# Rework of the kernel's tail: product order, layernorm engine and piecewise output stores for the last pair of row blocks

A Trainium2 kernel in Tile, reviewed for correctness before it was run.

## The reference

~~~python
import numpy as np
import jax
import jax.numpy as jnp
def _softmax(x, axis=-1):
    return jax.nn.softmax(x, axis=axis)
def _gelu(x):
    return jax.nn.gelu(x, approximate=True)
def _silu(x):
    return jax.nn.silu(x)
def _sigmoid(x):
    return jax.nn.sigmoid(x)
def _layernorm(x, axis=-1, eps=1e-05):
    m = jnp.mean(x, axis=axis, keepdims=True)
    v = jnp.var(x, axis=axis, keepdims=True)
    return (x - m) / jnp.sqrt(v + eps)
def _scatter_add(tgt, idx, src, axis=0):
    return tgt.at[idx].add(src)
def _segment_sum(src, seg, n):
    return jax.ops.segment_sum(src, seg, n)
kernel_name = 'mk_seq_postln_d1_jaxref_r8_eced0c'
def setup_inputs(seed: int=0):
    np.random.seed(seed)
    _w = jnp.asarray
    def _L0_attn_setup():
        import jax, jax.numpy as jnp
        import numpy as np
        import math
        B, S, DM = (1, 256, 512)
        H, HKV, HD = (32, 8, 128)
        EPS = 1e-06
        NEG_INF = -1e+30
        def _alibi_slopes(n_heads: int) -> np.ndarray:
            start = 2 ** (-2 ** (-(math.log2(n_heads) - 3)))
            return np.array([start * start ** i for i in range(n_heads)], dtype=np.float32)
        def _rmsnorm(t, w):
            tf = t.astype(jnp.float32)
            inv = jax.lax.rsqrt(jnp.mean(tf * tf, axis=-1, keepdims=True) + EPS)
            return (tf * inv * w).astype(t.dtype)
        key = jax.random.key(seed)
        ks = jax.random.split(key, 5)
        std = 0.02
        return {'x': jax.random.normal(ks[0], (B, S, DM), dtype=jnp.float32), 'Wq': jax.random.normal(ks[1], (H * HD, DM), dtype=jnp.float32) * std, 'Wk': jax.random.normal(ks[2], (HKV * HD, DM), dtype=jnp.float32) * std, 'Wv': jax.random.normal(ks[3], (HKV * HD, DM), dtype=jnp.float32) * std, 'Wo': jax.random.normal(ks[4], (H * HD, DM), dtype=jnp.float32).T * (std / math.sqrt(2 * 32)), 'q_norm_w': jnp.ones((HD,), dtype=jnp.float32), 'k_norm_w': jnp.ones((HD,), dtype=jnp.float32)}
    _L0_attn_in = _L0_attn_setup()
    def _L0_ffn_setup():
        import jax, jax.numpy as jnp
        import numpy as np
        D_MODEL = 512
        D_FF = 1376
        def _dequant_linear(x, w_int, scale):
            return jnp.einsum('bsd,fd->bsf', x, w_int.astype(x.dtype)) * scale
        key = jax.random.key(seed)
        ks = jax.random.split(key, 7)
        x = jax.random.normal(ks[0], (2, 256, D_MODEL), dtype=jnp.float32)
        gate_w = jax.random.randint(ks[1], (D_FF, D_MODEL), -127, 127, dtype=jnp.int32)
        up_w = jax.random.randint(ks[2], (D_FF, D_MODEL), -127, 127, dtype=jnp.int32)
        down_w = jax.random.randint(ks[3], (D_MODEL, D_FF), -127, 127, dtype=jnp.int32)
        gate_s = jax.random.uniform(ks[4], (D_FF,), dtype=jnp.float32) * 0.01 + 0.001
        up_s = jax.random.uniform(ks[5], (D_FF,), dtype=jnp.float32) * 0.01 + 0.001
        down_s = jax.random.uniform(ks[6], (D_MODEL,), dtype=jnp.float32) * 0.01 + 0.001
        return {'x': x, 'gate_w': gate_w, 'gate_s': gate_s, 'up_w': up_w, 'up_s': up_s, 'down_w': down_w, 'down_s': down_s}
    _L0_ffn_in = _L0_ffn_setup()
    _d = {'L0_attn_x': _L0_attn_in['x'], 'L0_attn_Wq': _L0_attn_in['Wq'], 'L0_attn_Wk': _L0_attn_in['Wk'], 'L0_attn_Wv': _L0_attn_in['Wv'], 'L0_attn_Wo': _L0_attn_in['Wo'], 'L0_attn_q_norm_w': _L0_attn_in['q_norm_w'], 'L0_attn_k_norm_w': _L0_attn_in['k_norm_w'], 'L0_ffn_gate_w': _L0_ffn_in['gate_w'], 'L0_ffn_gate_s': _L0_ffn_in['gate_s'], 'L0_ffn_up_w': _L0_ffn_in['up_w'], 'L0_ffn_up_s': _L0_ffn_in['up_s'], 'L0_ffn_down_w': _L0_ffn_in['down_w'], 'L0_ffn_down_s': _L0_ffn_in['down_s']}
    _x0 = _d['L0_attn_x']
    _d['L0_attn_x'] = jax.random.normal(jax.random.fold_in(jax.random.key(seed), 1), (2, 512, 512), dtype=_x0.dtype)
    del _x0
    return _d
def reference(L0_attn_x, L0_attn_Wq, L0_attn_Wk, L0_attn_Wv, L0_attn_Wo, L0_attn_q_norm_w, L0_attn_k_norm_w, L0_ffn_gate_w, L0_ffn_gate_s, L0_ffn_up_w, L0_ffn_up_s, L0_ffn_down_w, L0_ffn_down_s):
    def _L0_attn_ref(x, Wq, Wk, Wv, Wo, q_norm_w, k_norm_w):
        import jax, jax.numpy as jnp
        import numpy as np
        import math
        B, S, DM = (1, 256, 512)
        H, HKV, HD = (32, 8, 128)
        EPS = 1e-06
        NEG_INF = -1e+30
        def _alibi_slopes(n_heads: int) -> np.ndarray:
            start = 2 ** (-2 ** (-(math.log2(n_heads) - 3)))
            return np.array([start * start ** i for i in range(n_heads)], dtype=np.float32)
        def _rmsnorm(t, w):
            tf = t.astype(jnp.float32)
            inv = jax.lax.rsqrt(jnp.mean(tf * tf, axis=-1, keepdims=True) + EPS)
            return (tf * inv * w).astype(t.dtype)
        b, s, _ = x.shape
        G = H // HKV
        q = (x @ Wq.T).reshape(b, s, H, HD).transpose(0, 2, 1, 3)
        k = (x @ Wk.T).reshape(b, s, HKV, HD).transpose(0, 2, 1, 3)
        v = (x @ Wv.T).reshape(b, s, HKV, HD).transpose(0, 2, 1, 3)
        q = _rmsnorm(q, q_norm_w)
        k = _rmsnorm(k, k_norm_w)
        qg = q.reshape(b, HKV, G, s, HD)
        scores = jnp.einsum('bkgqd,bksd->bkgqs', qg, k) / math.sqrt(HD)
        slopes = jnp.asarray(_alibi_slopes(H)).reshape(HKV, G)
        pos = jnp.arange(s, dtype=jnp.float32)
        rel = pos[None, :] - pos[:, None]
        bias = jnp.where(rel > 0, NEG_INF, slopes[:, :, None, None] * rel)
        attn = jax.nn.softmax(scores + bias[None], axis=-1)
        out = jnp.einsum('bkgqs,bksd->bkgqd', attn, v)
        out = out.reshape(b, H, s, HD).transpose(0, 2, 1, 3).reshape(b, s, H * HD)
        return out @ Wo.T
    def _L0_ffn_ref(x, gate_w, gate_s, up_w, up_s, down_w, down_s):
        import jax, jax.numpy as jnp
        import numpy as np
        D_MODEL = 512
        D_FF = 1376
        def _dequant_linear(x, w_int, scale):
            return jnp.einsum('bsd,fd->bsf', x, w_int.astype(x.dtype)) * scale
        gate = jax.nn.silu(_dequant_linear(x, gate_w, gate_s))
        up = _dequant_linear(x, up_w, up_s)
        h = gate * up
        return _dequant_linear(h, down_w, down_s)
    x = L0_attn_x
    x = _layernorm(x + _L0_attn_ref(x, L0_attn_Wq, L0_attn_Wk, L0_attn_Wv, L0_attn_Wo, L0_attn_q_norm_w, L0_attn_k_norm_w), axis=-1)
    x = _layernorm(x + _L0_ffn_ref(x, L0_ffn_gate_w, L0_ffn_gate_s, L0_ffn_up_w, L0_ffn_up_s, L0_ffn_down_w, L0_ffn_down_s), axis=-1)
    return x
_drawn_inputs = setup_inputs
def setup_inputs(seed=0):
    import zlib
    import numpy as np
    out = dict(_drawn_inputs(seed))
    spreads = {'L0_attn_q_norm_w': (1.0, 0.2), 'L0_attn_k_norm_w': (1.0, 0.2)}
    factors = {}
    for name, (base, spread) in spreads.items():
        noise = np.random.default_rng([zlib.crc32(name.encode()), seed]).standard_normal(out[name].shape)
        drawn = base * np.exp(spread * noise) if base else spread * noise
        out[name] = jnp.asarray(drawn.astype(out[name].dtype))
    for name, factor in factors.items():
        out[name] = (out[name] * factor).astype(out[name].dtype)
    return out
~~~

## The kernel before

This version passed the check below.

Parts that the change does not touch are left out, as marked.

~~~python
import math
from contextlib import ExitStack
import concourse.bass as bass
import concourse.tile as tile
from concourse import mybir
from concourse.bass import ts
from concourse.masks import make_identity
from concourse._compat import with_exitstack
F32 = mybir.dt.float32
I32 = mybir.dt.int32
AF = mybir.ActivationFunctionType
ALU = mybir.AluOpType
AX = mybir.AxisListType
ENG = mybir.EngineType
P = 128
B, S, DM = 2, 512, 512
H, HKV, HD = 32, 8, 128
G = H // HKV
DFF = 1376
T = B * S
NT = T // P
NTB = S // P
NK = DM // P
NF = -(-DFF // P)
FL = DFF - (NF - 1) * P
KF = (NF - 1) // 2
Q = 32
NQ = P // Q
W3 = 3 * HD
WO = DM // 2
NTH = S // 2
H2 = P // 2
RMS_EPS = 1e-6
LN_EPS = 1e-5
NEG_INF = -1e30
MAX_INIT = 3e38
EARLY = 4
_START = 2 ** (-(2 ** (-(math.log2(H) - 3))))
SLOPES = [_START * _START**i for i in range(H)]
def pe(n):
    return max(0.14, n / 600)
TR = 0.107
# ... lines 43 to 50 left out
LAG = {"PE": 0.22, "DVE": 0.1, "ACT": 0.12, "POOL": 0.2, "SP": 0.1, "ACTQ": 0.1, "NONE": 0.0}
TABLE = 1.28
class Ring:
# ... lines 54 to 70 left out
    def take(self, b):
        k = self.room()[1]
        self.slots[k] = b
        b.tile = self.pool.tile(self.shape, self.dtype, tag=f"{self.name}{k}", name=b.name, bufs=1)
# ... lines 75 to 81 left out
class Work:
    def __init__(self):
        self.ops = []
        self.wrote, self.read = {}, {}
    def add(self, costs, prio, fn, reads=(), writes=(), after=(), table=None, lag=0.0, port=False):
        op = {
            "costs": costs,
# ... lines 89 to 232 left out
):
    nc = tc.nc
    PSUM = bass.MemoryType.PSUM
# ... lines 236 to 238 left out
    W = Work()
    vec = {"DVE": nc.vector, "POOL": nc.gpsimd}
    stages = {k: ctx.enter_context(ExitStack()) for k in ("all", "qkv", "att", "up", "down")}
    def open_pool(stage, name, bufs=1, side="left", space=None, **kw):
        if space is not None:
            kw["space"] = space
        return stages[stage].enter_context(tc.tile_pool(name=name, bufs=bufs, side=side, **kw))
# ... lines 246 to 303 left out
    A = lambda buf: (buf, 0)
# ... lines 305 to 307 left out
    NP = len(pairs)
    NU = len(units)
    first_pair = {}
    for p, (g, b, i) in enumerate(pairs):
        first_pair.setdefault(g, p)
    def load(mb, prio, fn, writes, reads=(), queue="SP", after=()):
        engine = {"SP": nc.sync, "ACTQ": nc.scalar}[queue]
        W.add({queue: mb / 0.3}, prio, lambda e: fn(engine), reads, writes, after)
    w_qkv, w_o = {}, {}
    def load_qkv(g, prio):
# ... lines 318 to 320 left out
        for kc in range(NK):
            at = prio + 0.01 * kc
            def queries(ns, kc=kc, at=at, queue="SP"):
                load(
                    0.13 * len(ns),
# ... lines 326 to 331 left out
                )
            def other(n, kc=kc, at=at, queue="ACTQ"):
                load(
                    0.066,
# ... lines 336 to 342 left out
            if g == 0 and kc == 0:
                queries((0,))
                load_x(0, kc, 0, at, "ACTQ", 2)
                other(0, queue="SP")
                queries((1,), queue="ACTQ")
                other(1, queue="SP")
            else:
                queries((0, 1))
                if g == 0:
                    load_x(0, kc, 0, at, "ACTQ")
                    other(0)
                    other(1)
        if g > 0:
            for n, other in enumerate((wkt, wvt)):
                load(
                    0.26,
                    prio + 0.05,
                    lambda q, n=n, other=other: q.dma_start(
                        w[:, :, n, 2 * HD :],
                        other[:, ts(g, HD)].rearrange("(kc p) c -> p kc c", p=P),
                    ),
                    [(w, ("kv", n, kc)) for kc in range(NK)],
                )
    def load_x(b, kc, q, prio, queue="SP", parts=1):
        n = NTH // parts
        for k in range(parts):
            c0 = q * NTH + k * n
            load(
                0.13 / parts,
                prio + 0.0001 * k,
                lambda e, c0=c0: e.dma_start(
                    xT[b][:, kc, c0 : c0 + n], xt[ts(kc, P), b * S + c0 : b * S + c0 + n]
                ),
                [(xT[b], (kc, c0 // P + m)) for m in range(n // P)],
                queue=queue,
            )
    def x_keys(b, kcs, blocks):
# ... lines 380 to 383 left out
    def load_o(g, prio):
        wo = Buf(r_wo, f"wo_{g}")
        w_o[g] = wo
        load(
            1.05,
            prio,
            lambda q: q.dma_start(wo.tile, wot[ts(g, G * HD), :].rearrange("(h p) c -> p h c", p=P)),
            [A(wo)],
        )
    def start(e):
        make_identity(nc, ident.tile)
        nc.gpsimd.memset(nhalf.tile, -0.5)
    W.add({"POOL": 0.7}, -9.0, start, (), [A(ident), A(nhalf)])
    def idle(e):
        for k in range(14):
            nc.tensor.transpose(warm[:, ts(k % 4, P)], ident.tile, ident.tile)
    warm = Buf(r_pt, "warm")
    W.add({"PE": 2.9}, -9.0, idle, [A(ident)], [A(warm)])
    load_qkv(0, -9.0)
    load(0.01, -8.9, lambda q: q.dma_start(qw.tile, qnw), [A(qw)])
    load(0.01, -8.9, lambda q: q.dma_start(kw.tile, knw), [A(kw)])
    W.add(
        {"DVE": 0.2},
        -5.0,
        lambda e: nc.vector.tensor_scalar_mul(qw.tile, qw.tile, 1.0 / math.sqrt(HD)),
        [A(qw)],
        [A(qw)],
# ... lines 411 to 414 left out
    load_o(0, -8.4)
    load(
        2.1,
        -8.3,
        lambda q: q.dma_start(y.tile, x.rearrange("(t p) c -> p t c", p=P)),
        [(y, (t, n)) for t in range(NT) for n in range(2)],
    )
    def make_rel(h):
        nc.gpsimd.iota(
            rel[ts(h, Q), :],
            pattern=[[1, S]],
            base=-(S - Q),
            channel_multiplier=-1,
            allow_small_or_imprecise_dtypes=True,
        )
        nc.gpsimd.affine_select(
            out=rel[ts(h, Q), :],
            in_=rel[ts(h, Q), :],
            compare_op=ALU.is_ge,
            fill=NEG_INF,
# ... lines 435 to 438 left out
    for h in range(G):
        W.add({"POOL": 1.2}, -4.0 + 0.1 * h, lambda e, h=h: make_rel(h), (), [(rel, h)])
    for i in range(NTB):
        W.add(
            {"DVE": 0.1 + 0.00085 * NQ * (i + 1) * P},
            -8.0 + i,
            lambda e, i=i: nc.vector.memset(pr_of[i].tile, 0.0),
            (),
            [(pr_of[i], a) for a in range(NQ)] + [(pr_of[i], ("x", a)) for a in range(2)],
# ... lines 448 to 450 left out
    def make_bias(g, prio):
        bg = Buf(r_bias, f"bias_{g}")
        bias[g] = bg
        for h in range(G):
            W.add(
                {"POOL": 0.65},
                prio,
                lambda e, h=h: nc.gpsimd.tensor_scalar(
                    bg[ts(h, Q), :], rel[ts(h, Q), :], SLOPES[g * G + h], 1.0, ALU.mult, ALU.mult
                ),
                [(rel, h)],
                [(bg, h)],
                lead,
            )
    def rsqrt(dst, src, n, prio, dst_keys, src_keys):
        W.add(
            {"POOL": 0.4 + 0.157 * n},
            prio,
            lambda e: nc.gpsimd.tensor_tensor(
                dst(), src(), nhalf[:, :n], ALU.pow
            ),
            src_keys + [A(nhalf)],
            dst_keys,
        )
    def tensor(n, prio, dst, a, b, alu, reads, writes, who=("DVE", "POOL"), sbuf=None, after=()):
        cost = {"DVE": dve(n), "POOL": pool_tt(n)}
        W.add(
            {e: cost[e] for e in who},
            prio,
            lambda e: vec[e].tensor_tensor(dst(), a(), b(), alu),
            reads,
            writes,
            after,
            port=len(who) > 1 if sbuf is None else sbuf,
        )
    def sums_a(n, prio, s, a, s_key, a_keys, **kw):
        add, sub = ALU.add, ALU.subtract
        k = a_keys
        f = lambda r, c: (lambda: a(r, c))
        g = lambda j: (lambda: s(j))
        tensor(n, prio, g(0), f(1, 0), f(1, 1), add, k(1, 0) + k(1, 1), [s_key(0)], **kw)
        tensor(n, prio, g(2), f(0, 0), f(1, 0), sub, k(0, 0) + k(1, 0), [s_key(2)], **kw)
        tensor(n, prio, g(1), g(0), f(0, 0), sub, [s_key(0)] + k(0, 0), [s_key(1)], **kw)
        tensor(n, prio, g(3), f(0, 1), g(1), sub, k(0, 1) + [s_key(1)], [s_key(3)], **kw)
    def sums_b(n, prio, t, b, t_key, b_keys, **kw):
        sub = ALU.subtract
        k = b_keys
        f = lambda r, c: (lambda: b(r, c))
        g = lambda j: (lambda: t(j))
        tensor(n, prio, g(0), f(0, 1), f(0, 0), sub, k(0, 1) + k(0, 0), [t_key(0)], **kw)
        tensor(n, prio, g(1), f(1, 1), g(0), sub, k(1, 1) + [t_key(0)], [t_key(1)], **kw)
        tensor(n, prio, g(2), f(1, 1), f(0, 1), sub, k(1, 1) + k(0, 1), [t_key(2)], **kw)
        tensor(n, prio, g(3), f(1, 0), g(1), sub, k(1, 0) + [t_key(1)], [t_key(3)], **kw)
    PLAN = [
        (1, "a", (0, 0), (0, 0), True),
        (2, "c", (0, 1), (1, 0), True),
        (6, "a", 1, 1, False),
        (7, "a", 2, 2, False),
        (4, "a", (1, 1), 3, False),
        (5, "b", 0, 0, True),
        (3, "b", 3, (1, 1), False),
    ]
    def seven(prio, a, b, rows, width, depth, name, done, homes=(r_f, r_f, r_f)):
        banks = {k: Buf(home, f"p{k}_{name}") for k, home in zip("abc", homes)}
        def product(which, k, fa, fb, fresh):
            bank = banks[k]
            def mm(e):
                for c in range(depth):
                    nc.tensor.matmul(
                        bank[:rows, :width],
                        lhsT=a(fa, c),
                        rhs=b(fb, c),
                        start=(fresh and c == 0),
                        stop=(c == depth - 1),
                        skip_group_check=True,
                    )
            reads = a.keys(fa) + b.keys(fb) + ([] if fresh else [A(bank)])
            W.add({"PE": depth * pe(width)}, prio, mm, reads, [A(bank)])
        for which, k, fa, fb, fresh in PLAN:
            product(which, k, fa, fb, fresh)
            done(which, banks[k])
    class Factor:
        def __init__(self, ap, keys):
            self.ap, self.keys = ap, keys
        def __call__(self, f, c):
            return self.ap(f, c)
    def sums_x(b, q, prio, after=()):
        def blocks(r, k):
            return xT[b].tile.rearrange("p kc (q r c) -> p kc q r c", q=2, r=2)[
                :, 2 * k : 2 * k + 2, q, r, :
            ]
        sums_a(
            2 * P,
            prio,
            lambda j: sx[b][:, j, :, q * P : (q + 1) * P],
            blocks,
            lambda j: (sx[b], (j, q)),
            lambda r, k: x_keys(b, (2 * k, 2 * k + 1), (2 * q + r,)),
            after=after,
        )
    t_q, t_o = {}, {}
    def sums_q(g, prio):
        t = Buf(r_tq, f"tq_{g}_{len(W.ops)}")
        t_q[g] = t
        w = w_qkv[g]
        sums_b(
            2 * W3,
            prio,
            lambda j: t[:, j],
            lambda r, n: w[:, 2 * r : 2 * r + 2, n, :],
            lambda j: (t, j),
            lambda r, n: w_keys(g, (2 * r, 2 * r + 1), (n,)),
        )
    def sums_o(g, prio, after):
        t = Buf(r_to, f"to_{g}_{len(W.ops)}")
        t_o[g] = t
        w = w_o[g]
        sums_b(
            2 * WO,
            prio,
            lambda j: t[:, j],
            lambda r, n: w[:, 2 * r : 2 * r + 2, n * WO : (n + 1) * WO],
            lambda j: (t, j),
            lambda r, n: [A(w)],
            after=after,
        )
    c_of, qTs, kTs, vs, v2s, prTs, aTs = {}, {}, {}, {}, {}, {}, {}
    def copy_op(n, prio, dst, src, reads, writes, who=("ACT", "DVE")):
        def fn(e):
            if e == "ACT":
                nc.scalar.copy(dst(), src())
            else:
                vec[e].tensor_copy(dst(), src())
        cost = {"ACT": act(n), "DVE": dve(n), "POOL": 0.18 + 0.00086 * n}
        W.add({e: cost[e] for e in who}, prio, fn, reads, writes)
    def project_plain(p, prio):
# ... lines 587 to 590 left out
        banks = {}
        for (r, n), rg in zip([(0, 0), (0, 1), (1, 0), (1, 1)], (r_f, r_f, r_f, r_po)):
            banks[r, n] = Buf(rg, f"pp_{r}_{n}")
        for kc in range(NK):
            for (r, n), bank in banks.items():
                def mm(e, r=r, n=n, kc=kc, bank=bank):
                    nc.tensor.matmul(
                        bank[:, :W3],
                        lhsT=xT[b][:, kc, ts(i + r, P)],
                        rhs=w[:, kc, n, :],
                        start=(kc == 0),
                        stop=(kc == NK - 1),
                    )
                reads = x_keys(b, (kc,), (i + r,)) + w_keys(g, (kc,), (n,)) + ([A(bank)] if kc else [])
                W.add({"PE": pe(W3)}, prio + 0.01 * kc + 0.004 * r, mm, reads, [A(bank)])
        for (r, n), bank in banks.items():
# ... lines 607 to 614 left out
    def project(p, prio):
# ... lines 616 to 629 left out
        def add(r, n, bank):
# ... lines 631 to 640 left out
            )
        def done(which, bank):
            if which == 1:
                copy(0, 0, bank)
            elif which == 2:
                add(0, 0, bank)
            elif which == 6:
                copy(0, 1, bank)
            elif which == 7:
                copy(1, 1, bank)
            elif which == 5:
                add(1, 1, bank)
            elif which == 4:
                copy(1, 0, bank)
            else:
                add(0, 1, bank)
        def a_ap(f, ch):
            if isinstance(f, tuple):
                return xT[b][:, 2 * f[1] + ch, ts(i + f[0], P)]
            return sx[b][:, f, ch, (i // 2) * P : (i // 2 + 1) * P]
        def a_keys(f):
            if isinstance(f, tuple):
                return x_keys(b, (2 * f[1], 2 * f[1] + 1), (i + f[0],))
            return [(sx[b], (f, i // 2))]
        def b_ap(f, ch):
            if isinstance(f, tuple):
                return w[:, 2 * f[0] + ch, f[1], :]
            return t[:, f, ch, :]
        def b_keys(f):
            if isinstance(f, tuple):
                return w_keys(g, (2 * f[0], 2 * f[0] + 1), (f[1],))
            return [(t, f)]
        seven(prio, Factor(a_ap, a_keys), Factor(b_ap, b_keys), P, W3, 2, f"q{p}", done)
    def heads(p, prio):
        g, b, i = pairs[p]
# ... lines 676 to 683 left out
        for r in range(2):
# ... lines 685 to 692 left out
            )
        for rs in ((0,), (1,)) if p == 0 else ((0, 1),):
            lo, hi = rs[0], rs[-1] + 1
            n = len(rs) * (G + 1)
            cut = lambda t, lo=lo, hi=hi: t[:, lo:hi]
            keys = lambda t, rs=rs: [(t, r) for r in rs]
            W.add(
                {"DVE": 0.15 + 0.135 * n},
# ... lines 701 to 791 left out
    def scores(u, prio):
# ... lines 793 to 851 left out
        for a in range(NQ):
            w = i * P + (a + 1) * Q
            pieces = [(0, w, pr, 0, [(pr, a)])]
            if i % 2 == 0 and a < 2:
                pieces = [(i * P, H2, pr_of[i + 1], (i + 1) * P + H2, [(pr_of[i + 1], ("x", a))])]
                if i > 0:
                    pieces.append((0, i * P, pr, 0, [(pr, a)]))
            for c0, n, to, c1, keys in pieces:
                W.add(
                    {"POOL": pool_ts(n)},
                    prio,
                    lambda e, a=a, c0=c0, n=n, to=to, c1=c1: nc.gpsimd.tensor_scalar(
# ... lines 864 to 866 left out
                        1.0,
                        ALU.mult,
                        ALU.mult,
                    ),
                    [(pr, a), A(rden)],
                    keys,
                )
    def attend(u, prio):
# ... lines 875 to 878 left out
        for j in range(i + 1):
            pt, prT = Buf(r_pt, f"pt_{key}_{j}"), Buf(r_prT, f"prT_{key}_{j}")
            prTs[u, j] = prT
            tiles = (2, 3) if j == i and r == 0 else (2, 3, 0, 1) if j == i else (0, 1, 2, 3)
            reads = [(pr, a) for a in tiles]
            if j == i and r:
                reads += [(pr, ("x", a)) for a in range(2)]
            def transposes(e, j=j, pt=pt, tiles=tiles):
                for k, a in enumerate(tiles):
                    nc.tensor.transpose(pt[:, ts(k, P)], pr[:, a, ts(j, P)], ident.tile)
            n = len(tiles)
            W.add({"PE": n * TR}, prio, transposes, reads + [A(ident)], [A(pt)])
# ... lines 891 to 899 left out
        for j in range(i + 1):
            prT = prTs[u, j]
            n = S // 2 if j == i else S
            W.add(
                {"PE": pe(n)},
                prio + 0.4,
                lambda e, j=j, prT=prT, n=n: nc.tensor.matmul(
# ... lines 907 to 910 left out
                    stop=(j == i),
                    skip_group_check=True,
                ),
                [A(prT), (v, j)] + ([A(po)] if j else []),
                [A(po)],
            )
        if r == 0:
            aTs[p] = Buf(r_aT, f"aT_{p}")
        aT = aTs[p]
        a0 = 0 if i else 2
        cells = lambda r, lo, hi: aT[:, r].rearrange("p h (a r) -> p a h r", a=NQ)[:, lo:hi]
        rows = lambda t, lo, hi: t.tile.rearrange("p (a h r) -> p a h r", a=NQ, h=G)[:, lo:hi]
        copy_op(
            (NQ - a0) * P,
            prio + 0.4,
            lambda: cells(r, a0, NQ),
            lambda: rows(po, a0, NQ),
            [A(po)],
            [(aT, (r, h)) for h in range(a0 // 2, 2)],
# ... lines 930 to 934 left out
        def halves(e):
            for k, (bank, val) in enumerate(zip(banks, (v[:, i, :], v2.tile))):
                nc.tensor.matmul(
                    bank[:, : S // 2],
                    lhsT=val[k * H2 : (k + 1) * H2],
                    rhs=prT[k * H2 : (k + 1) * H2, S // 2 :],
                    start=True,
                    stop=True,
                    tile_position=(k * H2, 0),
                )
# ... lines 945 to 951 left out
        for k, bank in ((1, banks[0]), (0, banks[1])):
            key_k = [(aT, (k, 0))]
            if i - 1 + k == 0:
                copy_op(
                    S // 2,
                    prio + 0.4,
                    lambda k=k: cells(k, 0, 2),
                    lambda bank=bank: rows(bank, 0, 2),
                    [A(bank)],
                    key_k,
                )
            else:
                tensor(
                    S // 2,
                    prio + 0.4,
                    lambda k=k: cells(k, 0, 2),
                    lambda k=k: cells(k, 0, 2),
                    lambda bank=bank: rows(bank, 0, 2),
                    ALU.add,
                    [A(bank)] + key_k,
                    key_k,
                    ("DVE",),
                )
    def accumulate(t, prio):
        def add(r, n, bank):
            cell = lambda: y[:, t + r, n * WO : (n + 1) * WO]
            key = (y, (t + r, n))
            tensor(
                WO, prio, cell, cell, lambda: bank[:, :WO], ALU.add, [A(bank), key], [key], ("DVE",)
            )
        def done(which, bank):
            if which in (1, 2):
                add(0, 0, bank)
            elif which == 6:
                add(0, 1, bank)
            elif which in (7, 5):
                add(1, 1, bank)
            elif which == 4:
                add(1, 0, bank)
            else:
                add(0, 1, bank)
        return done, add
    def project_out(p, prio):
        g, b, i = pairs[p]
        t = b * NTB + i
        aT, so, w, tt = aTs[p], Buf(r_so, f"so_{p}"), w_o[g], t_o[g]
        sums_a(
            2 * P,
            prio,
            lambda j: so[:, j],
            lambda r, k: aT[:, r, 2 * k : 2 * k + 2, :],
            lambda j: (so, j),
            lambda r, k: [(aT, (r, 0)), (aT, (r, 1))],
        )
        def a_ap(f, ch):
            return aT[:, f[0], 2 * f[1] + ch, :] if isinstance(f, tuple) else so[:, f, ch, :]
        def a_keys(f):
            return [(aT, (f[0], 0)), (aT, (f[0], 1))] if isinstance(f, tuple) else [(so, f)]
        def b_ap(f, ch):
            if isinstance(f, tuple):
                return w[:, 2 * f[0] + ch, f[1] * WO : (f[1] + 1) * WO]
            return tt[:, f, ch, :]
        def b_keys(f):
            return [A(w)] if isinstance(f, tuple) else [(tt, f)]
        done, _ = accumulate(t, prio)
        seven(prio, Factor(a_ap, a_keys), Factor(b_ap, b_keys), P, WO, 2, f"o{p}", done)
    def layernorm(t, prio, dst, dst_keys, name):
        stats, mv = Buf(r_stats, f"stats_{name}"), Buf(r_mv, f"mv_{name}")
        ve, rstd = Buf(r_ve, f"ve_{name}"), Buf(r_rstd, f"rstd_{name}")
        for n in range(2):
            W.add(
                {"DVE": dve(WO)},
                prio,
                lambda e, n=n: nc.vector.bn_stats(stats[:, n, :], y[:, t, n * WO : (n + 1) * WO]),
                [(y, (t, n))],
                [(stats, n)],
            )
        W.add(
            {"DVE": 0.2},
            prio,
            lambda e: nc.vector.bn_aggr(mv.tile, stats.tile),
            [(stats, 0), (stats, 1)],
            [A(mv)],
        )
        W.add(
            {"DVE": 0.16},
            prio,
            lambda e: nc.vector.tensor_scalar_add(ve.tile, mv[:, 1:2], LN_EPS),
            [A(mv)],
            [A(ve)],
        )
        rsqrt(lambda: rstd.tile, lambda: ve.tile, 1, prio, [A(rstd)], [A(ve)])
        W.add(
            {"DVE": 0.6},
            prio,
            lambda e: nc.vector.tensor_scalar(
                dst(), y[:, t, :], mv[:, 0:1], rstd.tile, ALU.subtract, ALU.mult
            ),
            [A(mv), A(rstd), (y, (t, 0)), (y, (t, 1))],
            dst_keys,
            port=True,
        )
    x1T, tx = {}, {}
    def norm1(t, prio):
        b, i = divmod(t, NTB)
        layernorm(t, prio, lambda: y[:, t, :], [(y, (t, 0)), (y, (t, 1))], f"a{t}")
        pt = Buf(r_pt, f"ptx_{t}")
        if i == 0:
            x1T[b] = Buf(r_xT, f"x1T_{b}")
        xb = x1T[b]
        def transposes(e):
            for kc in range(NK):
                nc.tensor.transpose(pt[:, ts(kc, P)], y[:, t, ts(kc, P)], ident.tile)
        W.add(
            {"PE": NK * TR}, prio, transposes, [(y, (t, 0)), (y, (t, 1)), A(ident)], [A(pt)]
        )
        copy_op(
            S,
            prio,
            lambda: xb[:, :, ts(i, P)],
            lambda: pt.tile.rearrange("p (kc c) -> p kc c", kc=NK),
            [A(pt)],
            [(xb, i)],
        )
        if i == NTB - 1:
            tb = Buf(r_sx, f"tx_{b}")
            tx[b] = tb
            sums_b(
                2 * NTH,
                prio,
                lambda j: tb[:, j],
                lambda r, n: xb[:, 2 * r : 2 * r + 2, n * NTH : (n + 1) * NTH],
                lambda j: (tb, j),
                lambda r, n: [(xb, 2 * n), (xb, 2 * n + 1)],
            )
    for g in (0,):
        make_bias(g, -1.0)
    for p in range(NP):
        g, b, i = pairs[p]
        u = 2 * p
        if p == first_pair[g]:
            if g > 0:
                load_qkv(g, u - 14.0)
                load_o(g, u - 10.0)
                make_bias(g, u - 2.0)
        if p == 0 or g != pairs[p - 1][0]:
            sums_q(g, u - 3.0)
        if p == 0:
            project_plain(p, u - 2.4)
        else:
            if g == 0 or (g == 1 and b == 0 and i == 0):
                sums_x(b, i // 2, u - 3.0, lead if p > 1 else ())
            project(p, u - 2.4)
        heads(p, u - 1.8)
# ... lines 1106 to 1137 left out
    r_h1 = ring("down", "h1", 1, [P, NF, S], F32, gate_down)
    r_wd = ring("down", "wd", 1, [P, NF, DM], F32, gate_down)
    r_wdi = ring("down", "wdi", 2, [P, DM], I32, gate_down)
    r_td = ring("down", "td", 1, [P, 4, KF, WO], F32, gate_down)
    r_sh = ring("down", "sh", 2, [P, 4, KF, P], F32, gate_down)
    r_o = ring("down", "o", 2, [P, DM], F32, gate_down)
    load(0.01, -6.0, lambda q: q.dma_start(gs_sb.tile, gs), [A(gs_sb)])
    load(0.01, -6.0, lambda q: q.dma_start(us_sb.tile, us), [A(us_sb)])
    load(0.26, -6.0, lambda q: q.dma_start(ds_sb.tile, ds.to_broadcast([P, DM])), [A(ds_sb)])
    hT = {}
    def ffn_weights(fc, key, prio):
        f0, fw = fc * P, min(P, DFF - fc * P)
        wi, wf, sw = Buf(r_wi, f"wi_{key}"), Buf(r_wf, f"wf_{key}"), Buf(r_sw, f"sw_{key}")
        for k, src in enumerate((gwt, uwt)):
            load(
                0.26,
                prio - 1.5,
# ... lines 1155 to 1159 left out
            copy_op(
# ... lines 1161 to 1165 left out
                [(wf, k)],
                ("ACT", "POOL"),
            )
        sums_a(
# ... lines 1170 to 1178 left out
    def ffn_up(fc, b, weights, prio):
# ... lines 1180 to 1185 left out
        h, xb, tb = hT[b], x1T[b], tx[b]
        homes = ((r_f, r_f, r_f), (r_sc, r_sc, r_po))[turn[0] % 2]
        turn[0] += 1
        def copy(n, bank):
# ... lines 1190 to 1198 left out
        def add(n, bank):
# ... lines 1200 to 1209 left out
            )
        def done(which, bank):
            if which == 1:
                copy(0, bank)
            elif which == 2:
                add(0, bank)
            elif which == 6:
                copy(1, bank)
            elif which == 7:
                copy(3, bank)
            elif which == 5:
                add(3, bank)
            elif which == 4:
                copy(2, bank)
            else:
                add(1, bank)
                finish()
        def finish():
            gcol, ucol = lambda: gs_sb[:fw, fc : fc + 1], lambda: us_sb[:fw, fc : fc + 1]
            gate = lambda: gu[:fw, 0:2, :].rearrange("p n c -> p (n c)")
            W.add(
                {"ACT": act(S, True)},
                prio,
                lambda e: nc.scalar.activation(sg[:fw, :], gate(), AF.Sigmoid, scale=gcol()),
# ... lines 1234 to 1237 left out
            W.add(
                {"DVE": 0.75},
                prio,
                lambda e: nc.vector.scalar_tensor_tensor(
                    sg[:fw, :], gate(), gcol(), sg[:fw, :], ALU.mult, ALU.mult
                ),
                [(gu, 0), (gu, 1), A(gs_sb), A(sg)],
                [A(sg)],
                port=True,
            )
            W.add(
                {"DVE": 0.75},
                prio,
                lambda e: nc.vector.scalar_tensor_tensor(
                    h[:fw, fc, :],
                    gu[:fw, 2:4, :].rearrange("p n c -> p (n c)"),
                    ucol(),
                    sg[:fw, :],
                    ALU.mult,
                    ALU.mult,
                ),
                [(gu, 2), (gu, 3), A(us_sb), A(sg)],
                [(h, (fc, 0)), (h, (fc, 1))],
                port=True,
            )
            finished.append(W.ops[-1])
        def a_ap(f, ch):
            if isinstance(f, tuple):
                return wf[:, f[0], 2 * f[1] + ch, :fw]
            return sw[:, f, ch, :fw]
        def a_keys(f):
            return [(wf, f[0])] if isinstance(f, tuple) else [(sw, f)]
        def b_ap(f, ch):
            if isinstance(f, tuple):
                return xb[:, 2 * f[0] + ch, f[1] * NTH : (f[1] + 1) * NTH]
            return tb[:, f, ch, :]
        def b_keys(f):
            return [(xb, 2 * f[1]), (xb, 2 * f[1] + 1)] if isinstance(f, tuple) else [(tb, f)]
        seven(prio, Factor(a_ap, a_keys), Factor(b_ap, b_keys), fw, NTH, 2, f"h{key}", done, homes)
    base = NU + 3.0
    visits = [(fc, (0,)) for fc in range(EARLY)]
# ... lines 1279 to 1287 left out
    for fc in range(NF):
        fw = min(P, DFF - fc * P)
        wdi = Buf(r_wdi, f"wdi_{fc}")
        pace = [finished[EARLY + fc]]
        load(
            0.26,
            base + 4.0 + fc,
            lambda q, fc=fc, fw=fw, wdi=wdi: q.dma_start(
                wdi[:fw, :], dwt[fc * P : fc * P + fw, :]
            ),
            [A(wdi)],
            after=[finished[EARLY + fc - 1]],
        )
        tensor(
            DM,
            base + 4.5 + fc,
            lambda fc=fc, fw=fw: wd[:fw, fc, :],
            lambda fw=fw, wdi=wdi: wdi[:fw, :],
            lambda fw=fw: ds_sb[:fw, :],
            ALU.mult,
            [A(wdi), A(ds_sb)],
            [(wd, fc)],
            ("DVE",),
            sbuf=True,
            after=pace,
        )
    for c in range(KF):
        sums_b(
            WO,
            base + 16.0 + c,
            lambda j, c=c: td[:, j, c],
            lambda r, n, c=c: wd[:, KF * r + c, n * WO : (n + 1) * WO],
            lambda j, c=c: (td, (j, c)),
            lambda r, n, c=c: [(wd, KF * r + c)],
            after=[finished[EARLY + NF + c]],
        )
    def ffn_down(t, prio):
        b, i = divmod(t, NTB)
        q = i // 2
        h = hT[b]
        homes = ((r_f, r_f, r_f), (r_sc, r_sc, r_po))[(t // 2) % 2]
        sh = Buf(r_sh, f"sh_{t}")
        for_half = lambda k: [(h, (KF * k + c, q)) for c in range(KF)]
        sums_a(
            KF * P,
            prio - 0.5,
            lambda j: sh[:, j],
            lambda r, k: h[:, KF * k : KF * k + KF, ts(i + r, P)],
            lambda j: (sh, j),
            lambda r, k: for_half(k),
        )
        done, add = accumulate(t, prio)
        def a_ap(f, ch):
            if isinstance(f, tuple):
                return h[:, KF * f[1] + ch, ts(i + f[0], P)]
            return sh[:, f, ch, :]
        def a_keys(f):
            return for_half(f[1]) if isinstance(f, tuple) else [(sh, f)]
        def b_ap(f, ch):
            if isinstance(f, tuple):
                return wd[:, KF * f[0] + ch, f[1] * WO : (f[1] + 1) * WO]
            return td[:, f, ch, :]
        def b_keys(f):
            if isinstance(f, tuple):
                return [(wd, KF * f[0] + c) for c in range(KF)]
            return [(td, (f, c)) for c in range(KF)]
        for r in (0, 1):
            bank = Buf(r_pt, f"ps_{t + r}")
            W.add(
                {"PE": pe(DM)},
                prio,
                lambda e, r=r, bank=bank: nc.tensor.matmul(
                    bank.tile,
                    lhsT=h[:FL, NF - 1, ts(i + r, P)],
                    rhs=wd[:FL, NF - 1, :],
                    start=True,
                    stop=True,
                ),
                [(h, (NF - 1, q)), (wd, NF - 1)],
                [A(bank)],
            )
            keys = [(y, (t + r, 0)), (y, (t + r, 1))]
            tensor(
                DM,
                prio,
                lambda r=r: y[:, t + r, :],
                lambda r=r: y[:, t + r, :],
                lambda bank=bank: bank.tile,
                ALU.add,
                [A(bank)] + keys,
                keys,
                ("DVE",),
            )
        seven(prio, Factor(a_ap, a_keys), Factor(b_ap, b_keys), P, WO, KF, f"d{t}", done, homes)
        for r in (1, 0):
            o = Buf(r_o, f"o_{t + r}")
            layernorm(t + r, prio, lambda o=o: o.tile, [A(o)], f"b{t + r}")
            load(
                0.26,
                prio,
                lambda q, r=r, o=o: q.dma_start(out[ts(t + r, P), :], o.tile),
                (),
                [A(o)],
            )
    for t in range(0, NT, 2):
        ffn_down(t, base + 2 * NF + 0.5 * t)
    W.emit()
def kernel(**inputs):
    import numpy as np
    import concourse.bacc as bacc
    from concourse.bass_utils import run_bass_kernel_spmd
    a = {k: np.asarray(v) for k, v in inputs.items()}
    x = a["L0_attn_x"].reshape(T, DM)
    def columns(v):
        padded = np.zeros(NF * P, v.dtype)
        padded[:DFF] = v
        return padded.reshape(NF, P).T
    laid_out = {
        "x": x,
        "xt": x.T,
        "wqt": a["L0_attn_Wq"].T,
        "wkt": a["L0_attn_Wk"].T,
        "wvt": a["L0_attn_Wv"].T,
        "wot": a["L0_attn_Wo"].T,
        "qnw": a["L0_attn_q_norm_w"].reshape(HD, 1),
        "knw": a["L0_attn_k_norm_w"].reshape(HD, 1),
        "gwt": a["L0_ffn_gate_w"].T,
        "gs": columns(a["L0_ffn_gate_s"]),
        "uwt": a["L0_ffn_up_w"].T,
        "us": columns(a["L0_ffn_up_s"]),
        "dwt": a["L0_ffn_down_w"].T,
        "ds": a["L0_ffn_down_s"].reshape(1, DM),
    }
    nc = bacc.Bacc("TRN2", target_bir_lowering=False, num_devices=1)
    arrays, args = {}, []
    for name, v in laid_out.items():
        v = np.ascontiguousarray(v)
        arrays[f"in_{name}_dram"] = v
        args.append(
            nc.dram_tensor(
                f"in_{name}_dram", v.shape, mybir.dt.from_np(v.dtype), kind="ExternalInput"
            ).ap()
        )
    args.append(nc.dram_tensor("out_dram", (T, DM), F32, kind="ExternalOutput").ap())
    with tile.TileContext(nc) as tc:
        post_ln_block(tc, *args)
    r = run_bass_kernel_spmd(nc, [arrays], core_ids=[0])
    return r.results[0]["out_dram"].reshape(B, S, DM)
~~~

## The change

The change shortens the end of the kernel, where the last two row blocks of the FFN output are finished, normalised and stored. A second product order, `APART`, completes row block 0 of the last pair before row block 1, so the first layernorm can start while TensorE still works. That first block is normalised on GpSimd. The second is normalised on VectorE in two column halves, whose stores go out on two DMA queues. All other row blocks keep the old order, engine and single store.

~~~diff
--- before.py
+++ after.py
@@ -509,9 +509,10 @@
         (4, "a", (1, 1), 3, False),
         (5, "b", 0, 0, True),
         (3, "b", 3, (1, 1), False),
     ]
-    def seven(prio, a, b, rows, width, depth, name, done, homes=(r_f, r_f, r_f)):
+    APART = [PLAN[k] for k in (0, 1, 2, 5, 3, 6, 4)]
+    def seven(prio, a, b, rows, width, depth, name, done, homes=(r_f, r_f, r_f), plan=PLAN):
         banks = {k: Buf(home, f"p{k}_{name}") for k, home in zip("abc", homes)}
         def product(which, k, fa, fb, fresh):
             bank = banks[k]
             def mm(e):
@@ -525,9 +526,9 @@
                         skip_group_check=True,
                     )
             reads = a.keys(fa) + b.keys(fb) + ([] if fresh else [A(bank)])
             W.add({"PE": depth * pe(width)}, prio, mm, reads, [A(bank)])
-        for which, k, fa, fb, fresh in PLAN:
+        for which, k, fa, fb, fresh in plan:
             product(which, k, fa, fb, fresh)
             done(which, banks[k])
     class Factor:
         def __init__(self, ap, keys):
@@ -1014,9 +1015,9 @@
         def b_keys(f):
             return [A(w)] if isinstance(f, tuple) else [(tt, f)]
         done, _ = accumulate(t, prio)
         seven(prio, Factor(a_ap, a_keys), Factor(b_ap, b_keys), P, WO, 2, f"o{p}", done)
-    def layernorm(t, prio, dst, dst_keys, name):
+    def layernorm(t, prio, dst, dst_keys, name, engine="DVE", pieces=1):
         stats, mv = Buf(r_stats, f"stats_{name}"), Buf(r_mv, f"mv_{name}")
         ve, rstd = Buf(r_ve, f"ve_{name}"), Buf(r_rstd, f"rstd_{name}")
         for n in range(2):
             W.add(
@@ -1040,18 +1041,25 @@
             [A(mv)],
             [A(ve)],
         )
         rsqrt(lambda: rstd.tile, lambda: ve.tile, 1, prio, [A(rstd)], [A(ve)])
-        W.add(
-            {"DVE": 0.6},
-            prio,
-            lambda e: nc.vector.tensor_scalar(
-                dst(), y[:, t, :], mv[:, 0:1], rstd.tile, ALU.subtract, ALU.mult
-            ),
-            [A(mv), A(rstd), (y, (t, 0)), (y, (t, 1))],
-            dst_keys,
-            port=True,
-        )
+        n = DM // pieces
+        for k in range(pieces):
+            W.add(
+                {engine: 0.05 + 0.00107 * n if engine == "DVE" else 0.8},
+                prio,
+                lambda e, k=k: vec[engine].tensor_scalar(
+                    dst()[:, ts(k, n)],
+                    y[:, t, ts(k, n)],
+                    mv[:, 0:1],
+                    rstd.tile,
+                    ALU.subtract,
+                    ALU.mult,
+                ),
+                [A(mv), A(rstd), (y, (t, 0)), (y, (t, 1))],
+                dst_keys[k : k + 1] if pieces > 1 else dst_keys,
+                port=engine == "DVE",
+            )
     x1T, tx = {}, {}
     def norm1(t, prio):
         b, i = divmod(t, NTB)
         layernorm(t, prio, lambda: y[:, t, :], [(y, (t, 0)), (y, (t, 1))], f"a{t}")
@@ -1336,8 +1344,10 @@
             lambda j: (sh, j),
             lambda r, k: for_half(k),
         )
         done, add = accumulate(t, prio)
+        last = t == NT - 2
+        plan = APART if last else PLAN
         def a_ap(f, ch):
             if isinstance(f, tuple):
                 return h[:, KF * f[1] + ch, ts(i + f[0], P)]
             return sh[:, f, ch, :]
@@ -1377,19 +1387,27 @@
                 [A(bank)] + keys,
                 keys,
                 ("DVE",),
             )
-        seven(prio, Factor(a_ap, a_keys), Factor(b_ap, b_keys), P, WO, KF, f"d{t}", done, homes)
-        for r in (1, 0):
+        seven(prio, Factor(a_ap, a_keys), Factor(b_ap, b_keys), P, WO, KF, f"d{t}", done, homes, plan)
+        for r in (0, 1) if last else (1, 0):
             o = Buf(r_o, f"o_{t + r}")
-            layernorm(t + r, prio, lambda o=o: o.tile, [A(o)], f"b{t + r}")
-            load(
-                0.26,
-                prio,
-                lambda q, r=r, o=o: q.dma_start(out[ts(t + r, P), :], o.tile),
-                (),
-                [A(o)],
-            )
+            pieces = 2 if last and r == 1 else 1
+            keys = [(o, k) for k in range(pieces)]
+            engine = "POOL" if last and r == 0 else "DVE"
+            layernorm(t + r, prio, lambda o=o: o.tile, keys, f"b{t + r}", engine, pieces)
+            n = DM // pieces
+            for k in range(pieces):
+                load(
+                    0.26 / pieces,
+                    prio,
+                    lambda q, r=r, o=o, k=k: q.dma_start(
+                        out[ts(t + r, P), ts(k, n)], o[:, ts(k, n)]
+                    ),
+                    (),
+                    keys[k : k + 1],
+                    queue=("SP", "ACTQ")[k],
+                )
     for t in range(0, NT, 2):
         ffn_down(t, base + 2 * NF + 0.5 * t)
     W.emit()
 def kernel(**inputs):
~~~

## The check

The check is the build for the chip, then a run in the instruction-level simulator with its race detector on. The run must end, and the outputs must be finite and agree with the reference within bounds. The ways it can end:

A. it passes
B. a data race: two accesses to the same memory (SBUF, PSUM or DRAM) that nothing orders, a PSUM bank conflict among them
C. a semaphore race: a wait that different increments can meet, or an increment or clear that is not ordered with a wait and can change what the wait sees
D. deadlock or hang: instructions wait on each other for ever, whether the build finds the cycle, the simulator stops, or the run times out
E. NaN or inf turns up in an output or on the way
F. wrong values: finite, but they differ from the reference by more than the check allows
G. a read of memory that was never written or still holds another tile's data, or an access out of bounds
H. the build refuses the kernel: no space, an operand or instruction that the hardware rules do not allow, or a check of the builder such as low-precision accumulation
I. the chip stops the program with an error

## The review, before the run

**Product order.** `APART` issues products 1, 2, 6, 5, 7, 3, 4.
- Bank `a` still sees 1, 6, 7, 4 and bank `b` still sees 5, 3. Bank `c` sees only 2.
- The fresh products (1, 2, 5) still come first in their own banks, so each `start` clears only its own bank's bits. This matches the `first_mm` rule on the Trainium skill's "PSUM — Partial Sum Buffer" page.
- `done` reads U2 after 6, U3 after 7, P5 after 5, P5+P3 after 3 and U3+P4 after 4. The sums are unchanged.
- A later product lists `A(bank)` as a read and a write, so it follows the DVE add that read the bank.
- Banks are first written in the order a, c, b, as before. At `t = 6` the homes are `(r_sc, r_sc, r_po)`, also as before. No new slot demand arises.

**Layernorm.**
- The lambda uses `n` late, but `n = DM // pieces` is assigned once after the `bn_stats` loop, whose lambdas bind `n=n`. Each call has its own scope, so this `n` is right.
- `k` is bound by default.
- With `pieces == 1`, `ts(0, 512)` covers the row and all of `dst_keys` is passed, so `norm1` is unchanged.
- With two pieces, the writes are keys `(o, 0)` and `(o, 1)`, and each store reads its own key.
- The conditional in the cost dictionary parses as intended.

**GpSimd `tensor_scalar`.** Its operands `y`, `mv`, `rstd` and `o` are SBUF fp32 buffers, so no PSUM is touched. The kernel already runs `nc.gpsimd.tensor_scalar` with two ops. Two per-partition scalars of one dtype look acceptable, with a small remaining risk at build.

**Buffers and queues.** `r_o` has two slots and the last pair uses two buffers. The ACT queue already carries loads. The two half stores touch disjoint columns, so there is no race and no new wait cycle.

**Stores in `ffn_down`: the least trusted place.** The lambda is `lambda q, r=r, o=o, k=k: q.dma_start(out[ts(t + r, P), ts(k, n)], o[:, ts(k, n)])`. It binds `r`, `o` and `k`, but not `n`.

`n = DM // pieces` is assigned inside `for r in (0, 1) if last else (1, 0)`, so it is one variable of the `ffn_down` call. `load` only wraps the function (`lambda e: fn(engine)`) and hands it to `W.add`. A `Buf` gets its tile when its ring takes a slot, so these functions must run in `W.emit()`, after every `ffn_down` has returned.

In calls with `t` = 0, 2 and 4, both trips set `n = 512`, so late binding does no harm.

In the last call, `t = 6`:
- Trip `r = 0`: `pieces = 1`, `n = 512`, one store with `k = 0`.
- Trip `r = 1`: `pieces = 2`, `n = 256`, stores with `k = 0` and `k = 1`.
- At emission `n` is 256 for all three stores.

The `r = 1` stores cover columns 0:256 and 256:512, which is correct. The single `r = 0` store becomes `out[768:896, 0:256]` from `o[:, 0:256]`. No instruction writes `out[768:896, 256:512]`. The GpSimd normalisation does fill all of `o`, because its own `n` is 512, but the right half is dropped.

The DMA is well formed, so the build, the ordering and the race detector have nothing to object to. The run ends with 128 × 256 = 32,768 output elements never stored (batch 1, positions 256–383, columns 256–511). The simulator fills unwritten memory with NaN, so those elements should come back as NaN and fail the finiteness test. If the output buffer started at zero instead, the same hole would show as wrong values.

Binding `n=n` in that lambda would close the hole.

Chances: A 3%, B 1%, C 1%, D 1%, E 81%, F 8%, G 3%, H 2%, I 0%.

Forecast: E.

## The result

The version produced NaN or inf.

~~~text
output 0 (2, 512, 512): relative error nan (under 2e-2 is asked for); farthest at (1, 256, 256): nan for -1.5910283327102661; 32768 of 524288 elements are not finite
~~~

## The repair

A later version passed the same check. Against the failing version:

~~~diff
--- before.py
+++ after.py
@@ -1394,19 +1394,19 @@
             pieces = 2 if last and r == 1 else 1
             keys = [(o, k) for k in range(pieces)]
             engine = "POOL" if last and r == 0 else "DVE"
             layernorm(t + r, prio, lambda o=o: o.tile, keys, f"b{t + r}", engine, pieces)
             n = DM // pieces
             for k in range(pieces):
                 load(
                     0.26 / pieces,
                     prio,
-                    lambda q, r=r, o=o, k=k: q.dma_start(
+                    lambda q, r=r, o=o, k=k, n=n: q.dma_start(
                         out[ts(t + r, P), ts(k, n)], o[:, ts(k, n)]
                     ),
                     (),
                     keys[k : k + 1],
                     queue=("SP", "ACTQ")[k],
                 )
     for t in range(0, NT, 2):
         ffn_down(t, base + 2 * NF + 0.5 * t)
     W.emit()
~~~

## Why

**The fault.** The store in `ffn_down` is queued as a function that runs later:

`lambda q, r=r, o=o, k=k: q.dma_start(`
`out[ts(t + r, P), ts(k, n)], o[:, ts(k, n)]`

It binds `r`, `o` and `k` when it is made. It looks up `n` when it is called. `n = DM // pieces` sits inside the loop over `r`, but a Python loop makes no new scope, so one call of `ffn_down` has one `n`. `load` hands the function to `W.add`, and `W.emit()` stands after the last `ffn_down` call.

**The arithmetic.** The calls take `t` = 0, 2, 4 and 6, and `last = t == NT - 2` is true only at 6.

- At `t` = 0, 2 and 4, `pieces` is 1 on both trips. `n` ends as 512 and every store covers the whole row.
- At `t` = 6 the first trip is `r` = 0, with `pieces` 1 and `n` 512. One store is queued, with `k` = 0.
- The second trip is `r` = 1, with `pieces` 2. `n` becomes 256 and two stores are queued, with `k` = 0 and 1.
- When the functions run, all three see 256. The two stores of `r` = 1 cover columns 0:256 and 256:512, as meant. The store of `r` = 0 covers only `out[ts(6, P), 0:256]`.

No other line shown stores into rows 768 to 895, columns 256 to 511. That is 128 × 256 = 32768 elements, the count in the message. Row 768 is batch 1, position 256, so the first missing element is (1, 256, 256), the place the message names. The NaN is the simulator's fill of output memory that no DMA wrote; it did not come from the arithmetic.

The tile itself was complete. In `layernorm`, `n = DM // pieces` is the last assignment to `n` in a call, and each call has its own scope, so the GpSimd pass over `o` had width 512. The narrow store copied half of a good tile. It was a legal DMA, its key names what the normalisation wrote, and Tile orders the two accesses, so neither the build nor the race detector stopped it.

**The repair.** One line changes: `n=n` joins the bound arguments. The store of `r` = 0 then keeps 512 and those of `r` = 1 keep 256. This cures the fault, because the missing columns are now stored; it does not merely hide the NaN.

The `APART` order, the normalisation on GpSimd, the column pieces and the second DMA queue are all unchanged in the version that passed. None of them is a fault in itself; the column pieces mattered because they gave `n` a second value in the last call.

**What is not settled.** The body of `emit` is left out, so the late call is read from `load`, from the place of `W.emit()` and from the result. A call made at once would have used 512 and left no hole. The exact count, the place and the one-line repair fit late binding.

## On a chip

Yes: the program as built never stores those 32768 output elements, so on a chip the caller would read whatever the output buffer held before, NaN or not. This rests on the code; nothing shown says what DRAM would hold there, and no chip run is shown.

## The review in hindsight

The review was right. The step that decided it was to list what the store function binds (`r`, `o` and `k`, "but not `n`") and then to follow `n` through the two trips at `t` = 6, where it goes from 512 to 256 before anything is emitted. It gave the place and the count, 32,768 elements in batch 1, positions 256 to 383, columns 256 to 511, and the message agrees. It also set this apart from the same-looking `n` in `layernorm`, which no later line of the call assigns again, and named `n=n` as the cure.

One small flaw is of wording: the product-order check uses labels such as U2 and P5 that the code does not define, which makes that closed suspicion hard to follow.

## What to carry to other kernels

When a kernel queues functions and runs them later, list every free name in each one and ask whether a later trip of the enclosing loop assigns it again. A size that was the same on every trip is harmless until a change makes one trip differ, as the split store did here. When a store is cut into pieces, add up the columns that the emitted stores cover for each row block. When a block of NaN has the size of a whole piece, check for a missing store as well as for bad arithmetic.
